# A change to a kernel

A Trainium2 kernel in raw Bass. Each change is traced through the code before it is run; then its result is given, and at the end why.

## The inputs

From the reference program:

~~~python
kernel_name = 'mk_prb_d1_jaxref_r4_9bbe10'
~~~

The reference program's inputs, by name, type and shape:

~~~text
L0_attn_x: float32 [2, 2048, 512]
L0_attn_Wq: float32 [512, 512]
L0_attn_bq: float32 [512]
L0_attn_Wk: float32 [512, 64]
L0_attn_bk: float32 [64]
L0_attn_Wv: float32 [512, 64]
L0_attn_bv: float32 [64]
L0_attn_Wo: float32 [512, 512]
L0_attn_bo: float32 [512]
L0_ffn_gate_w: float32 [512, 8]
L0_ffn_w_gate: float32 [8, 512, 352]
L0_ffn_w_up: float32 [8, 512, 352]
L0_ffn_w_down: float32 [8, 352, 512]
L0_ffn_sw_gate: float32 [512, 704]
L0_ffn_sw_up: float32 [512, 704]
L0_ffn_sw_down: float32 [704, 512]
~~~

## The kernel

This version passes the check below. Parts that the changes do not touch are left out, as marked.

~~~python
from contextlib import ExitStack
import concourse.bass as bass
from concourse import mybir
from concourse.alu_op_type import AluOpType as ALU
ACT = mybir.ActivationFunctionType
AX = mybir.AxisListType
F32 = mybir.dt.float32
F32R = mybir.dt.float32r
BF16 = mybir.dt.bfloat16
I32 = mybir.dt.int32
P = 128
MASKED = -3.0e38
EPS = 1e-5
def layer_kernel(nc, x, Wq, bq, Wk, bk, Wv, bv, Wo, bo, gate_w, w_gate, w_up, w_down,
                 sw_gate, sw_up, sw_down, out):
    B, T, D = x.shape
    E, _, H = w_gate.shape
    HS = sw_gate.shape[1]
    KV = Wk.shape[1]
    DH = 32
    NKV = KV // DH
    TILES = B * T // P
    DK = D // P
    HC = -(-H // P)
# ... lines 25 to 27 left out
    SLOT_TILES = 2 * B * T // P + E
    HG = P // DH
    GROUPS = D // P
    QB = 512
    NQB = T // QB
    KT = T // P
    SCALE = float(DH) ** -0.5
    KROWS = 3 * DH
    QROWS = KROWS + 2
# ... lines 37 to 46 left out
    slot_d = dram("slot_token_scratch", (SLOT_TILES * P, 1), I32)
# ... lines 48 to 55 left out
    def wait(eng, sem, value):
        if not isinstance(value, int) or value > 0:
            eng.wait_ge(sem, value)
    def wait_apart(eng, sem, value, passed):
        if not isinstance(value, int) or value > 0:
            eng.wait_ge(sem, value)
            eng.sem_inc(passed, 1)
    outer = ExitStack()
    with outer:
        def keep(name, shape, dt=F32):
            return outer.enter_context(nc.sbuf_tensor(name, shape, dt))
        ident = keep("ident", [P, P])
        ident16 = keep("ident16", [P, P], BF16)
        below16 = keep("masked_above_diagonal", [P, P], BF16)
        above16 = keep("masked_below_diagonal", [P, P], BF16)
# ... lines 71 to 76 stand in the diff
            def sb(name, shape, dt=F32):
                return ctx.enter_context(nc.sbuf_tensor(name, shape, dt))
            def pb(name, shape, dt=F32):
                return ctx.enter_context(nc.psum_tensor(name, shape, dt))
            def sem(name):
                return ctx.enter_context(nc.semaphore(name))
            raw_in = sb("raw_in", [P, DK, C_END])
            raw_gu = sb("raw_gu", [P, DK, 2 * HS])
            raw_dn = sb("raw_dn", [P, SC, D])
            in_h, in_l = sb("in_h", [P, DK, C_END], F32R), sb("in_l", [P, DK, C_END], F32R)
            gu_h, gu_l = sb("gu_h", [P, DK, 2 * HS], F32R), sb("gu_l", [P, DK, 2 * HS], F32R)
# ... lines 88 to 95 left out
            seed = sb("seed", [P, 1], I32)
            newton = sb("newton", [P, 3, 3])
            xn = sb("xn", [P, D])
            xT_h, xT_l = sb("xT_h", [P, DK, P], F32R), sb("xT_l", [P, DK, P], F32R)
            q_sb = sb("q_sb", [P, D])
# ... lines 101 to 109 stand in the diff
            p_x = pb("p_x", [P, DK, P])
            p_q = pb("p_q", [P, D])
# ... lines 112 to 114 left out
            p_g, p_u = p_gu[:, 0:2, 0:HS // 2], p_gu[:, 2:4, 0:HS // 2]
# ... lines 116 to 121 left out
            x_loaded, xr_loaded, xr_ready = sem("x_loaded"), sem("xr_loaded"), sem("xr_ready")
            ln_step, xn_done = sem("ln_step"), sem("xn_done")
# ... lines 124 to 137 stand in the diff
                    body(t)
                body(TILES - 2)
# ... lines 140 to 209 left out
            def _(act):
                act.wait_ge(w_loaded[0], 64)
                act.activation(in_h[:], raw_in[:], ACT.Copy).then_inc(w_hi, 1)
                def xT_hi(t):
                    act.wait_ge(xT_done, t + 1)
                    wait(act, qkv_done, t)
                    wait(act, gu_done, t)
                    act.activation(xT_h[:], p_x[:], ACT.Copy).then_inc(xTh_done, 1)
                xT_hi(0)
                act.wait_ge(w_loaded[1], 32)
                act.activation(gu_h[:], raw_gu[:], ACT.Copy).then_inc(w_hi, 1)
                act.wait_ge(w_loaded[2], 32)
                act.activation(dn_h[:, 0:SC - 1, :], raw_dn[:, 0:SC - 1, :], ACT.Copy).then_inc(w_hi, 1)
                act.activation(dn_h[0:S_REST, SC - 1, :], raw_dn[0:S_REST, SC - 1, :], ACT.Copy).then_inc(w_hi, 1)
                def body(t):
                    before, here, after = has(t)
                    if before:
                        act.wait_ge(hT_done, t)
                        act.activation(hT_h[:], p_hT[:, 0:SC, :], ACT.Copy).then_inc(hTh_done, 1)
# ... lines 229 to 236 stand in the diff
                    if after:
                        xT_hi(t + 1)
                steps(act, body)
            @block.vector
            def _(dve):
                def normalise(t):
                    base = LN_STEPS * t
                    n = 0
                    def done(ins):
                        nonlocal n
                        n += 1
                        ins.then_inc(ln_step, 1)
                        dve.wait_ge(ln_step, base + n)
                    dve.wait_ge(x_loaded, 16 * (t + 1))
                    done(dve.bn_stats(stats[:], xs[:]))
                    dve.sem_inc(passed, 1)
                    done(dve.bn_aggr(mean_var[:], stats[:]))
                    done(dve.tensor_scalar_add(ve[:], mean_var[:, 1:2], EPS))
                    done(dve.tensor_scalar(seed[:], ve[:].bitcast(I32), 1, None, ALU.logical_shift_right))
                    done(dve.tensor_scalar(seed[:], seed[:], -1.0, float(0x5F3759DF), ALU.mult, ALU.add))
                    y = seed[:].bitcast(F32)
                    for i in range(3):
                        done(dve.scalar_tensor_tensor(out=newton[:, i, 0:1], in0=y, scalar=y, in1=ve[:],
                                                      op0=ALU.mult, op1=ALU.mult))
                        done(dve.tensor_scalar(newton[:, i, 1:2], newton[:, i, 0:1], -0.5, 1.5, ALU.mult, ALU.add))
                        done(dve.tensor_tensor(newton[:, i, 2:3], newton[:, i, 1:2], y, ALU.mult))
                        y = newton[:, i, 2:3]
                    assert n == LN_STEPS
                    wait(dve, xT_done, t)
                    wait(dve, xn_stored, 16 * t)
                    dve.tensor_scalar(xn[:], xs[:], mean_var[:, 0:1], y, ALU.subtract, ALU.mult).then_inc(xn_done, 1)
# ... lines 268 to 283 left out
                def body(t):
# ... lines 285 to 288 left out
                    if here:
                        dve.wait_ge(qkv_done, t + 1)
                        wait(dve, kT_done, t)
                        dve.tensor_tensor(k_raw[:], p_kv[:, 0:KV].rearrange("p (g d) -> p g d", g=NKV),
                                          bias[:, C_KV:C_KV + KV].rearrange("p (g d) -> p g d", g=NKV),
                                          ALU.add).then_inc(k_split, 1)
                        dve.tensor_tensor(v_all[:, bass.ds(t, 1), :], p_kv[:, KV:2 * KV].unsqueeze(1),
                                          bias[:, C_KV + KV:C_GATE].unsqueeze(1), ALU.add)
                        dve.tensor_copy(logits[:, bass.ds(t, 1), :], p_kv[:, 2 * KV:2 * KV + E].unsqueeze(1))
                        dve.wait_ge(k_split, 4 * t + 1)
                        dve.tensor_copy(k_aug[:, :, 0:DH], k_raw[:]).then_inc(k_split, 1)
                        dve.tensor_copy(k_aug[:, :, DH:2 * DH], k_raw[:]).then_inc(k_split, 1)
                        dve.wait_ge(k_split, 4 * t + 3)
                        dve.tensor_tensor(k_aug[:, :, 2 * DH:3 * DH], k_raw[:], k_aug[:, :, 0:DH],
                                          ALU.subtract).then_inc(k_split, 1)
                        wait(dve, q_stored, 16 * t)
                        dve.tensor_tensor(q_sb[:], p_q[:], bias[:, 0:D], ALU.add).then_inc(qkv_out, 1)
                    if after:
# ... lines 307 to 323 stand in the diff
                        if not (isinstance(t, int) and t < 2):
                            dve.wait_ge(y_stored, 16 * (t - 1))
                        dve.tensor_tensor(y_sb[:], p_dn[:], xr[:], ALU.add).then_inc(y_done, 1)
                steps(dve, body)
            @block.tensor
            def _(pe):
                def product(dst, lhs, rhs, chunks, k_rows=None):
                    n, last = 0, 3 * chunks - 1
                    for c in range(chunks):
                        rows = P if k_rows is None or c < chunks - 1 else k_rows
                        for a, b in ((0, 0), (0, 1), (1, 0)):
                            ins = pe.matmul(dst, lhs[a][0:rows, c, :], rhs[b](c, rows), start=(n == 0),
                                            stop=(n == last))
                            n += 1
                    return ins
                def transpose_x(t):
                    pe.wait_ge(xn_done, t + 1)
                    wait(pe, xTl_done, t)
                    for c in range(DK):
                        ins = pe.transpose(p_x[:, c, :], xn[:, c * P:(c + 1) * P], ident[:])
# ... lines 344 to 348 left out
                def body(t):
# ... lines 350 to 359 left out
                    if before:
                        pe.wait_ge(h_done, t)
                        for c in range(SC):
                            ins = pe.transpose(p_hT[:, c, :], h[:, c * P:(c + 1) * P], ident[:])
                        ins.then_inc(hT_done, 1)
                    if here:
                        if isinstance(t, int) and t == 0:
                            pe.wait_ge(w_lo, 2)
                        for n in range(4):
                            if n == 2:
                                wait(pe, hTl_done, t)
                            ins = product(p_gu[:, n, 0:HS // 2], (xT_h, xT_l),
# ... lines 372 to 374 left out
                        for g in range(NKV):
                            ins = pe.transpose(p_kT[:, g, :], k_aug[:, g, :].bitcast(F32), ident[:])
# ... lines 377 to 387 left out
        with ExitStack() as ctx:
            def sb(name, shape, dt=F32):
                return ctx.enter_context(nc.sbuf_tensor(name, shape, dt))
            def sem(name):
                return ctx.enter_context(nc.semaphore(name))
            rank = sb("rank", [P, E])
            earlier = sb("earlier", [P, P])
# ... lines 395 to 401 stand in the diff
            chosen = sb("chosen", [P, 2, TILES, E])
            both = sb("both", [P, TILES, E])
# ... lines 404 to 407 left out
            cnt = sb("cnt", [P, 4, E])
            cnt_i = sb("cnt_i", [P, 2, E], I32)
# ... lines 410 to 421 stand in the diff
            @block.gpsimd
            def _(pool):
# ... lines 424 to 427 left out
                pool.iota(token[:], [[P, TILES]], base=0, channel_multiplier=1).then_inc(made, 1)
                pool.memset(ones[:], 1.0).then_inc(made, 1)
                pool.memset(zeros[:], 0.0).then_inc(made, 1)
                pool.memset(zero_slots[:], 0).then_inc(made, 1)
                pool.wait_ge(made, 6)
                pool.affine_select(out=earlier[:], in_=ones[:], pattern=[[1, P]], compare_op=ALU.is_gt, fill=0.0,
# ... lines 434 to 445 stand in the diff
                act.activation(score[:], tmp[:], ACT.Exp).then_inc(exp_done, 1)
            @block.tensor
            def _(pe):
# ... lines 449 to 451 left out
                pe.matmul(p_whole[:], ones[:], both[:], start=True, stop=True).then_inc(counted, 1)
            @block.vector
            def _(dve):
                n = 0
                def done(ins):
                    nonlocal n
                    n += 1
                    ins.then_inc(step, 1)
                    dve.wait_ge(step, n)
# ... lines 461 to 483 left out
                done(dve.tensor_tensor(within[:], within[:], p_within[:], ALU.add))
# ... lines 485 to 487 left out
                done(dve.tensor_scalar(cnt[:, 0, :], cnt_i[:, 1, :], float(P), None, ALU.mult))
                done(dve.tensor_tensor_scan(cnt[:, 1, :], cnt[:, 0, :], zeros[:, 0:E], 0.0, ALU.add, ALU.add))
                done(dve.tensor_tensor(cnt[:, 2, :], cnt[:, 1, :], cnt[:, 0, :], ALU.subtract))
                done(dve.tensor_tensor(within[:], within[:],
                                       cnt[:, 2, :].unsqueeze(1).to_broadcast([P, TILES, E]), ALU.add))
                for c in range(2):
                    done(dve.tensor_tensor(tmp[:], chosen[:, c], within[:], ALU.mult))
                    done(dve.tensor_reduce(slot_f[:, c, :], tmp[:], AX.X, ALU.add))
                done(dve.tensor_copy(slot_of[:], slot_f[:]))
# ... lines 497 to 503 stand in the diff
                                                  in1=owner[:, e - 1, :], op0=ALU.is_ge, op1=ALU.add))
                done(dve.tensor_copy(expert_of[:], owner[:, E - 2, :]))
        with ExitStack() as ctx:
            def sb(name, shape, dt=F32):
                return ctx.enter_context(nc.sbuf_tensor(name, shape, dt))
            def sem(name):
                return ctx.enter_context(nc.semaphore(name))
            UNITS = B * GROUPS
            k_next = sb("k_next", [QROWS, T], F32R)
            k_cur = sb("k_cur", [QROWS, T], F32R)
            v_cur = sb("v_cur", [P, KT, DH])
            ones = sb("ones_v", [P, DH])
            q_raw = sb("q_raw", [P, 2, 4, P])
            q_aug = sb("q_aug", [P, 2, 4, HG, QROWS], F32R)
            q_stack = sb("q_stack", [QROWS, 2, HG, T], F32R)
# ... lines 519 to 525 stand in the diff
            p_o = ctx.enter_context(nc.psum_tensor("p_o", [P, QB], F32))
            p_sum = ctx.enter_context(nc.psum_tensor("p_sum", [P, QB], F32))
            rows_set, k_loaded, kv_cur = sem("rows_set"), sem("k_loaded"), sem("kv_cur")
            q_loaded = [sem("q_loaded0"), sem("q_loaded1")]
            split_step, q_split = sem("split_step"), sem("q_split")
# ... lines 531 to 537 stand in the diff
                            for qb in range(NQB)]
                first = [[("t1", qb, h_) for h_ in range(HG)] for qb in range(NQB)]
                last = [[("t2", qb, h_) for h_ in range(HG)] for qb in range(NQB)]
                return [first[qb] + by_block[qb] + [("fin", qb)] + last[qb] for qb in range(NQB)]
            PREP = [a for blk in preparation() for a in blk]
            NUMBER = {}
# ... lines 544 to 547 left out
            STEPS = [(qb, kt) for qb in range(NQB) for kt in range(4 * (qb + 1))]
            NS = len(STEPS)
# ... lines 550 to 581 left out
            def _(sp):
                sp.wait_ge(rows_set, 2)
                sp.dma_start(k_next[0:KROWS, :].bitcast(F32), k_d[:, 0, :]).then_inc(k_loaded, 16)
                def load_q(u, qb):
                    slot = qb % 2
                    wait(sp, q_split, 4 * u + qb - 1)
                    src = q_d.rearrange("t p d -> p t d")[:, bass.ds(u // GROUPS * KT + 4 * qb, 4),
                                                          bass.ds(u % GROUPS * P, P)]
                    sp.dma_start(q_raw[:, slot], src).then_inc(q_loaded[slot], 16)
                def store_o(u, qb):
                    sp.wait_ge(o_ready, 4 * u + qb + 1)
                    dst = at_d[bass.ds(u, 1), :, qb * QB:(qb + 1) * QB].rearrange("a p q -> (a p) q")
                    sp.dma_start(dst, o_sb[:, qb % 2]).then_inc(o_stored[qb % 2], 16)
                for qb in range(NQB):
                    load_q(0, qb)
                def pair(i, work):
                    for half in range(2):
                        u = 2 * i + half
                        if half == 0 and not (isinstance(i, int) and i == UNITS // 2 - 1):
                            sp.wait_ge(kv_cur, 2 * (i + 1))
                            if isinstance(i, int):
                                sp.wait_ge(prep_read, len([a for a in ahead if a[0] != "fin"]))
# ... lines 604 to 635 stand in the diff
                    act.activation(k_cur[0:KROWS, :], k_next[0:KROWS, :].bitcast(F32), ACT.Copy).then_inc(kv_cur, 1)
                    for half in range(2):
                        u = 2 * i + half
                        for s, (qb, kt) in enumerate(STEPS):
                            q0 = q_first(qb, kt)
                            for pr in range(2):
                                act.wait_ge(sc_done, 2 * (NS * u + s) + pr + 1)
                                wait(act, pv_done, NS * u + s - 1)
# ... lines 644 to 649 stand in the diff
                FIN_STEPS = 2
                def atom(u, a):
                    qb = a[1]
                    if a[0] == "fin":
                        base = FIN_STEPS * (4 * u + qb)
                        dve.wait_ge(prep_read, ATOMS * u + NUMBER[("s", qb, HG - 1, 3, qb)] + 1)
                        n = 4 * HG * (qb + 1)
                        dve.tensor_reduce(row_max[:, qb % 2], chunk_max[:, qb % 2, 0:n].rearrange(
                            "p (r c) -> p r c", c=qb + 1), AX.X, ALU.max).then_inc(fin_step, 1)
                        dve.wait_ge(fin_step, base + 1)
                        rows = row_max[:, qb % 2].rearrange("p (h t) -> p t h", h=HG).unsqueeze(3)
                        hi = q_aug[:, qb % 2, :, :, KROWS:KROWS + 1]
                        dve.tensor_scalar(hi, rows, -1.0, None, ALU.mult).then_inc(fin_step, 1)
                        dve.wait_ge(fin_step, base + 2)
                        dve.scalar_tensor_tensor(out=q_aug[:, qb % 2, :, :, KROWS + 1:QROWS], in0=rows, scalar=-1.0,
                                                 in1=hi, op0=ALU.mult, op1=ALU.subtract).then_inc(max_done, 1)
                        return
                    n = NUMBER[a]
                    dve.wait_ge(prep_made, ATOMS * u + n + 1)
                    bank = p_prep[:, n % 2]
                    if a[0] == "s":
                        _, qb, h_, qt, c = a
                        at = (h_ * 4 + qt) * (qb + 1) + c
                        keys = 512 if c < qb else (qt + 1) * P
                        dve.tensor_reduce(chunk_max[:, qb % 2, at:at + 1], bank[:, 0:keys], AX.X,
                                          ALU.max).then_inc(prep_read, 1)
                    else:
                        _, qb, h_ = a
                        r0, r1 = (0, KROWS) if a[0] == "t1" else (KROWS, QROWS)
                        dve.tensor_copy(q_stack[r0:r1, par(u), h_, qb * QB:(qb + 1) * QB],
                                        bank[r0:r1, :]).then_inc(prep_read, 1)
                parity = {"of": 0}
                def par(u):
                    return parity["of"]
                def beside_step(u, half, atoms):
# ... lines 685 to 697 stand in the diff
                for a in ahead:
                    parity["of"] = 0
                    atom(0, a)
                def pair(i, work):
                    wait(dve, pv_done, NS * 2 * i)
                    dve.tensor_copy(v_cur[:], v_all[:, bass.ds(2 * i // GROUPS * KT, KT),
                                                    bass.ds(i % NKV * DH, DH)]).then_inc(kv_cur, 1)
# ... lines 705 to 713 stand in the diff
                def atom(u, half, ahead_by, a):
                    if a[0] == "fin":
                        return
                    n, qb, slot, par = NUMBER[a], a[1], a[1] % 2, (half + ahead_by) % 2
                    u = u + ahead_by
                    wait(pe, prep_read, ATOMS * u + n - 1)
                    bank = p_prep[:, n % 2]
                    if a[0] == "s":
                        _, qb, h_, qt, c = a
                        pe.wait_ge(prep_read, ATOMS * u + NUMBER[("t1", qb, h_)] + 1)
                        keys = keys_of(half, ahead_by) if keys_from is None else keys_from
                        q0 = qb * QB + qt * P
                        lhs = q_stack[0:KROWS, par, h_, q0:q0 + P]
                        if c < qb:
                            ins = pe.matmul(bank[:, 0:512], lhs, keys[0:KROWS, c * 512:(c + 1) * 512], start=True,
                                            stop=True)
                        else:
                            pe.matmul(bank[:, 0:(qt + 1) * P], lhs, keys[0:KROWS, c * 512:c * 512 + (qt + 1) * P],
                                      start=True, stop=False)
                            ins = pe.matmul(bank[:, qt * P:(qt + 1) * P], ident16[:], below16[:], start=False,
                                            stop=True)
                    else:
                        _, qb, h_ = a
                        if a[0] == "t1":
                            pe.wait_ge(q_split, 4 * u + qb + 1)
                            rows = KROWS
                        else:
                            pe.wait_ge(max_done, 4 * u + qb + 1)
                            rows = QROWS
                        for qt in range(4):
                            ins = pe.transpose(bank[0:rows, qt * P:(qt + 1) * P],
                                               q_aug[:, slot, qt, h_, 0:rows].bitcast(F32), ident[:])
                        if a[0] == "t2" and h_ == HG - 1:
                            ins.then_inc(prep_made, 1)
                            pe.wait_ge(prep_made, ATOMS * u + n + 1)
# ... lines 749 to 782 stand in the diff
                for a in ahead:
                    atom(0, 0, 0, a)
                keys_from = None
                def pair(i, work):
# ... lines 787 to 802 stand in the diff
                return ctx.enter_context(nc.sbuf_tensor(name, shape, dt))
            def pb(name, shape):
                return ctx.enter_context(nc.psum_tensor(name, shape, F32))
            def sem(name):
                return ctx.enter_context(nc.semaphore(name))
            w_gu = sb("w_gu", [P, E, DK, 2, H])
            w_dn = sb("w_dn", [P, E, HC, D])
            slot_token = sb("slot_token", [P, SLOT_TILES], I32)
# ... lines 811 to 819 stand in the diff
            p_x = pb("p_xr", [P, DK, P])
            p_g, p_u = pb("p_gr", [P, 512]), pb("p_ur", [P, 512])
            p_hT = pb("p_hTr", [P, HC, P])
            p_y = pb("p_yr", [P, D])
            w_loaded, slots_loaded, padded = sem("w_loaded_r"), sem("slots_loaded"), sem("padded")
# ... lines 825 to 834 stand in the diff
                body(1, 1)
                with eng.Fori(1, SLOT_TILES // 2 - 1) as i:
# ... lines 837 to 877 left out
            def _(act):
                def body(t, k):
                    before, here, after = has(t)
                    if here and isinstance(t, int) and t == 0:
                        act.wait_ge(xT_done, 1)
                        act.activation(xT[:], p_x[:], ACT.Copy).then_inc(xT_out, 1)
                    if before:
                        act.wait_ge(hT_done, t)
                        act.activation(hT[:], p_hT[:], ACT.Copy).then_inc(hT_out, 1)
# ... lines 887 to 893 stand in the diff
                    if before:
                        act.wait_ge(y_out, t)
# ... lines 896 to 899 left out
            def _(dve):
                dve.wait_ge(padded, 1)
# ... lines 902 to 916 stand in the diff
                            dve.wait_ge(y_stored, 16 * (t - 1))
# ... lines 918 to 920 left out
            def _(pe):
                def transpose_x(t, k):
                    pe.wait_ge(gathered[k], 16 * (t // 2 + 1))
                    wait(pe, xT_out, t)
                    for c in range(DK):
                        ins = pe.transpose(p_x[:, c, :], xg[:, k, c * P:(c + 1) * P], ident[:])
                    ins.then_inc(xT_done, 1)
                def expert(t):
                    pe.sem_inc(passed_pe, 1)
                    return pe.value_load(expert_of[0:1, bass.ds(t, 1)], min_val=0, max_val=E - 1)
                transpose_x(0, 0)
                def body(t, k):
                    before, here, after = has(t)
                    if before:
                        pe.wait_ge(h_done, t)
                        for c in range(HC):
                            ins = pe.transpose(p_hT[:, c, :], h[:, c * P:(c + 1) * P], ident[:])
                        ins.then_inc(hT_done, 1)
                    if here:
# ... lines 940 to 942 left out
                        for n, dst in enumerate((p_g, p_u)):
                            for c in range(DK):
                                w = w_gu[:, bass.ds(e, 1), c, n, :].rearrange("p a n -> p (a n)")
                                ins = pe.matmul(dst[:, 0:H], xT[:, c, :], w, start=(c == 0), stop=(c == DK - 1))
# ... lines 947 to 949 left out
                    if before:
# ... lines 951 to 954 left out
                        for c in range(HC):
                            r = P if c < HC - 1 else H_REST
                            w = w_dn[0:r, bass.ds(e, 1), c, :].rearrange("p a n -> p (a n)")
                            ins = pe.matmul(p_y[:], hT[0:r, c, :], w, start=(c == 0), stop=(c == HC - 1))
                        ins.then_inc(y_done, 1)
                both_slots(pe, body, SLOT_TILES)
        with ExitStack() as ctx:
            def sb(name, shape, dt=F32):
                return ctx.enter_context(nc.sbuf_tensor(name, shape, dt))
            def sem(name):
                return ctx.enter_context(nc.semaphore(name))
# ... lines 966 to 1067 left out
~~~

## The check

Each version is built for the chip and then run in the instruction-level simulator with its race detector on. The run must end, and the outputs must be finite and agree with the reference within bounds. A version can fail by a data race, a semaphore race, a deadlock, NaN or inf, wrong values, a read of memory that it has not written, or a refusal by the build. The simulator fills memory that was never written with NaN and refuses most reads of bytes that still belong to an earlier tile.

## Change 1, to the kernel above

~~~diff
--- before.py
+++ after.py
@@ -71,6 +71,8 @@
         logits = keep("logits", [P, TILES, E])
         v_all = keep("v_all", [P, TILES, KV])
         slot_of = keep("slot_of", [P, 2, TILES], I32)
+        token = keep("token", [P, TILES], I32)
+        row_i = keep("row_i", [P, 2, 2, TILES], I32)
         weight_of = keep("weight_of", [P, 2, TILES])
         expert_of = keep("expert_of", [P, SLOT_TILES], I32)
         with ExitStack() as ctx:
@@ -101,9 +103,7 @@
             k_raw = sb("k_raw", [P, NKV, DH])
             k_aug = sb("k_aug", [P, NKV, KROWS], F32R)
             k_sb = sb("k_sb", [KROWS, NKV, P], F32R)
-            eg = sb("eg", [P, HS])
-            sig = sb("sig", [P, HS])
-            gs = sb("gs", [P, HS])
+            act_g = sb("act_g", [P, HS])
             h = sb("h", [P, SC * P])
             hT_h, hT_l = sb("hT_h", [P, SC, P], F32R), sb("hT_l", [P, SC, P], F32R)
             y_sb = sb("y_sb", [P, D])
@@ -124,14 +124,13 @@
             xT_done, xTh_done, xTl_done = sem("xT_done"), sem("xTh_done"), sem("xTl_done")
             qkv_done, qkv_out, k_split = sem("qkv_done"), sem("qkv_out"), sem("k_split")
             kT_done, kT_out = sem("kT_done"), sem("kT_out")
-            gu_done, eg_done, h_step, h_done = sem("gu_done"), sem("eg_done"), sem("h_step"), sem("h_done")
+            gu_done, silu_done, h_done = sem("gu_done"), sem("silu_done"), sem("h_done")
             hT_done, hTh_done, hTl_done = sem("hT_done"), sem("hTh_done"), sem("hTl_done")
             dn_done, y_done = sem("dn_done"), sem("y_done")
             passed = sem("passed")
             xn_stored, q_stored, k_stored, y_stored = (sem("xn_stored"), sem("q_stored"), sem("k_stored"),
                                                        sem("y_stored"))
             LN_STEPS = 14
-            H_STEPS = 3
             def steps(eng, body):
                 body(0)
                 with eng.Fori(1, TILES - 2) as t:
@@ -229,8 +228,8 @@
                     if here:
                         act.wait_ge(gu_done, t + 1)
                         wait(act, h_done, t)
-                        act.activation(eg[:].rearrange("p (a n) -> p a n", a=2), p_g, ACT.Exp,
-                                       scale=-1.0).then_inc(eg_done, 1)
+                        act.activation(act_g[:].rearrange("p (a n) -> p a n", a=2), p_g,
+                                       ACT.Silu).then_inc(silu_done, 1)
                         act.wait_ge(kT_done, t + 1)
                         wait(act, k_stored, 16 * t)
                         act.activation(k_sb[:], p_kT, ACT.Copy).then_inc(kT_out, 1)
@@ -307,17 +306,10 @@
                         normalise(t + 1)
                         xT_lo(t + 1)
                     if here:
-                        def done(ins, n):
-                            ins.then_inc(h_step, 1)
-                            dve.wait_ge(h_step, H_STEPS * t + n)
-                        dve.wait_ge(eg_done, t + 1)
-                        done(dve.tensor_scalar_add(sig[:], eg[:], 1.0), 1)
-                        done(dve.reciprocal(sig[:], sig[:]), 2)
-                        done(dve.tensor_tensor(gs[:].rearrange("p (a n) -> p a n", a=2), p_g,
-                                               sig[:].rearrange("p (a n) -> p a n", a=2), ALU.mult), 3)
+                        dve.wait_ge(silu_done, t + 1)
                         wait(dve, hT_done, t)
                         dve.tensor_tensor(h[:, 0:HS].rearrange("p (a n) -> p a n", a=2), p_u,
-                                          gs[:].rearrange("p (a n) -> p a n", a=2), ALU.mult).then_inc(h_done, 1)
+                                          act_g[:].rearrange("p (a n) -> p a n", a=2), ALU.mult).then_inc(h_done, 1)
                     if before:
                         dve.wait_ge(dn_done, t)
                         dve.wait_ge(xr_ready, t)
@@ -395,7 +387,6 @@
             ones = sb("ones", [P, P])
             zeros = sb("zeros", [P, TILES])
             tile_start = sb("tile_start", [P, SLOT_TILES])
-            token = sb("token", [P, TILES], I32)
             score = sb("score", [P, TILES, E])
             tmp = sb("tmp", [P, TILES, E])
             left = sb("left", [P, TILES, E])
@@ -410,12 +401,11 @@
             owner = sb("owner", [P, E, SLOT_TILES])
             slot_f = sb("slot_f", [P, 2, TILES])
             zero_slots = sb("zero_slots", [P, SLOT_TILES], I32)
-            row_i = sb("row_i", [P, 2, 2, TILES], I32)
             p_within = ctx.enter_context(nc.psum_tensor("p_within", [P, TILES, E], F32))
             p_whole = ctx.enter_context(nc.psum_tensor("p_whole", [P, TILES, E], F32))
             made, step, exp_done, counted = sem("made"), sem("step"), sem("exp_done"), sem("counted")
             score_ready, both_ready = sem("score_ready"), sem("both_ready")
-            slots_ready, cleared, scattered = sem("slots_ready"), sem("cleared"), sem("scattered")
+            cleared = sem("cleared")
             def over_e(ap):
                 return ap.unsqueeze(2).to_broadcast([P, TILES, E])
             block = ctx.enter_context(nc.Block())
@@ -434,12 +424,6 @@
                                    base=0, channel_multiplier=-1).then_inc(made, 1)
                 pool.dma_start(slot_d.rearrange("(p t) o -> p (t o)", p=P), zero_slots[:]).then_inc(cleared, 16)
                 pool.wait_ge(cleared, 16)
-                pool.wait_ge(slots_ready, 1)
-                for c in range(2):
-                    for t in range(TILES):
-                        pool.indirect_dma_start(slot_d, bass.IndirectOffsetOnAxis(row_i[:, 1, c, t:t + 1], 0),
-                                                token[:, t:t + 1], None).then_inc(scattered, 16)
-                pool.wait_ge(scattered, 16 * 2 * TILES)
             @block.scalar
             def _(act):
                 act.wait_ge(score_ready, 1)
@@ -497,7 +481,7 @@
                 done(dve.tensor_scalar(row_i[:, 0], slot_of[:], P.bit_length() - 1, None, ALU.logical_shift_right))
                 done(dve.tensor_scalar(slot_f[:], slot_f[:], float(SLOT_TILES), None, ALU.mult))
                 dve.scalar_tensor_tensor(out=row_i[:, 1], in0=row_i[:, 0], scalar=float(1 - P * SLOT_TILES),
-                                         in1=slot_f[:], op0=ALU.mult, op1=ALU.add).then_inc(slots_ready, 1)
+                                         in1=slot_f[:], op0=ALU.mult, op1=ALU.add)
                 done(dve.tensor_scalar(owner[:, 0, :], tile_start[:], cnt[:, 1, 0:1], None, ALU.is_ge))
                 for e in range(1, E - 1):
                     done(dve.scalar_tensor_tensor(out=owner[:, e, :], in0=tile_start[:], scalar=cnt[:, 1, e:e + 1],
@@ -519,7 +503,9 @@
             chunk_max = sb("chunk_max", [P, 2, 4 * HG * NQB])
             row_max = sb("row_max", [P, 2, 4 * HG])
             probs = sb("probs", [P, 2, HG, QB])
-            inv_sum = sb("inv_sum", [P, QB])
+            o_raw = sb("o_raw", [P, 2, QB])
+            sum_raw = sb("sum_raw", [P, 2, QB])
+            inv_sum = sb("inv_sum", [P, 2, QB])
             o_sb = sb("o_sb", [P, 2, QB])
             p_prep = ctx.enter_context(nc.psum_tensor("p_prep", [P, 2, 512], F32))
             p_sc = ctx.enter_context(nc.psum_tensor("p_sc", [P, HG, QB], F32))
@@ -531,7 +517,8 @@
             prep_made, prep_read = sem("prep_made"), sem("prep_read")
             fin_step, max_done, aug_read = sem("fin_step"), sem("max_done"), sem("aug_read")
             sc_done, exp_done, pv_done = sem("sc_done"), sem("exp_done2"), sem("pv_done")
-            norm_step, o_ready, passed = sem("norm_step"), sem("o_ready"), sem("passed_a")
+            o_out, inv_done, o_ready = sem("o_out"), sem("inv_done"), sem("o_ready")
+            scattered, passed = sem("scattered"), sem("passed_a")
             o_stored = [sem("o_stored0"), sem("o_stored1")]
             def preparation():
                 by_block = [[("s", qb, h_, qt, c) for h_ in range(HG) for qt in range(4) for c in range(qb + 1)]
@@ -604,32 +591,56 @@
                             sp.dma_start(k_next[0:KROWS, :].bitcast(F32), k_d[:, bass.ds(i + 1, 1), :].rearrange(
                                 "r a t -> r (a t)")).then_inc(k_loaded, 16)
                         more = work[half] is not beside_none
+                        if more:
+                            load_q(u + 1, 0)
                         for qb in range(NQB):
-                            if more and qb < NQB:
-                                load_q(u + 1, qb)
+                            if more and qb + 1 < NQB:
+                                load_q(u + 1, qb + 1)
                             store_o(u, qb)
                 units(sp, pair)
                 for s in o_stored:
                     sp.wait_ge(s, 16 * 2 * UNITS)
             @block.gpsimd
             def _(pool):
-                def split(u):
+                def split(u, qb):
+                    slot = qb % 2
+                    pool.wait_ge(q_loaded[slot], 16 * (2 * u + qb // 2 + 1))
+                    wait(pool, aug_read, 4 * u + qb - 1)
+                    pool.sem_inc(passed, 1)
+                    raw = q_raw[:, slot].rearrange("p t (h d) -> p t h d", h=HG)
+                    pool.tensor_copy(q_aug[:, slot, :, :, 0:DH], raw).then_inc(split_step, 1)
+                    pool.tensor_copy(q_aug[:, slot, :, :, 2 * DH:3 * DH], raw).then_inc(split_step, 1)
+                    pool.wait_ge(split_step, 2 * (4 * u + qb + 1))
+                    pool.tensor_tensor(q_aug[:, slot, :, :, DH:2 * DH], raw, q_aug[:, slot, :, :, 0:DH],
+                                       ALU.subtract).then_inc(q_split, 1)
+                def weigh_out(u, qb):
+                    n, slot = 4 * u + qb, qb % 2
+                    pool.wait_ge(inv_done, 4 * (n + 1))
+                    wait(pool, o_stored[slot], 16 * (2 * u + qb // 2))
+                    pool.tensor_tensor(o_sb[:, slot], o_raw[:, slot], inv_sum[:, slot], ALU.mult).then_inc(o_ready, 1)
+                for qb in range(NQB):
+                    split(0, qb)
+                for c in range(2):
+                    for t in range(TILES):
+                        pool.indirect_dma_start(slot_d, bass.IndirectOffsetOnAxis(row_i[:, 1, c, t:t + 1], 0),
+                                                token[:, t:t + 1], None).then_inc(scattered, 16)
+                pool.wait_ge(scattered, 16 * 2 * TILES)
+                with pool.Fori(1, UNITS) as u:
+                    split(u, 0)
                     for qb in range(NQB):
-                        slot = qb % 2
-                        pool.wait_ge(q_loaded[slot], 16 * (2 * u + qb // 2 + 1))
-                        wait(pool, aug_read, 4 * u + qb - 1)
-                        pool.sem_inc(passed, 1)
-                        raw = q_raw[:, slot].rearrange("p t (h d) -> p t h d", h=HG)
-                        pool.tensor_copy(q_aug[:, slot, :, :, 0:DH], raw).then_inc(split_step, 1)
-                        pool.tensor_copy(q_aug[:, slot, :, :, 2 * DH:3 * DH], raw).then_inc(split_step, 1)
-                        pool.wait_ge(split_step, 2 * (4 * u + qb + 1))
-                        pool.tensor_tensor(q_aug[:, slot, :, :, DH:2 * DH], raw, q_aug[:, slot, :, :, 0:DH],
-                                           ALU.subtract).then_inc(q_split, 1)
-                split(0)
-                with pool.Fori(1, UNITS) as u:
-                    split(u)
+                        if qb + 1 < NQB:
+                            split(u, qb + 1)
+                        weigh_out(u - 1, qb)
+                for qb in range(NQB):
+                    weigh_out(UNITS - 1, qb)
             @block.scalar
             def _(act):
+                def take_out(u, qb):
+                    slot = qb % 2
+                    act.wait_ge(pv_done, NS * u + starts[qb + 1])
+                    wait(act, o_ready, 4 * u + qb - 1)
+                    act.activation(o_raw[:, slot], p_o[:], ACT.Copy).then_inc(o_out, 1)
+                    act.activation(sum_raw[:, slot], p_sum[:], ACT.Copy).then_inc(o_out, 1)
                 def pair(i, work):
                     act.wait_ge(k_loaded, 16 * (i + 1))
                     wait(act, pv_done, NS * 2 * i)
@@ -644,6 +655,9 @@
                                 act.activation(probs[:, s % 2, 2 * pr:2 * pr + 2, q0:QB],
                                                p_sc[:, 2 * pr:2 * pr + 2, q0:QB], ACT.Exp,
                                                scale=SCALE).then_inc(exp_done, 1)
+                            if s in starts[1:]:
+                                take_out(u, qb - 1)
+                        take_out(u, NQB - 1)
                 units(act, pair)
             @block.vector
             def _(dve):
@@ -685,13 +699,13 @@
                     for ahead_by, a in atoms:
                         parity["of"] = (half + ahead_by) % 2
                         atom(u + ahead_by, a)
-                def normalise(u, qb):
-                    n = 4 * u + qb
-                    dve.wait_ge(pv_done, NS * u + starts[qb + 1])
-                    dve.reciprocal(inv_sum[:], p_sum[:]).then_inc(norm_step, 1)
-                    dve.wait_ge(norm_step, n + 1)
-                    wait(dve, o_stored[qb % 2], 16 * (2 * u + qb // 2))
-                    dve.tensor_tensor(o_sb[:, qb % 2], p_o[:], inv_sum[:], ALU.mult).then_inc(o_ready, 1)
+                def invert(u, qb, piece):
+                    n, slot, w = 4 * u + qb, qb % 2, QB // 4
+                    if piece == 0:
+                        dve.wait_ge(o_out, 2 * (n + 1))
+                        wait(dve, o_ready, n - 1)
+                    dve.reciprocal(inv_sum[:, slot, piece * w:(piece + 1) * w],
+                                   sum_raw[:, slot, piece * w:(piece + 1) * w]).then_inc(inv_done, 1)
                 dve.memset(k_next[KROWS:QROWS, :].bitcast(F32), 1.0).then_inc(rows_set, 1)
                 dve.memset(k_cur[KROWS:QROWS, :].bitcast(F32), 1.0).then_inc(rows_set, 1)
                 dve.memset(ones[:], 1.0).then_inc(rows_set, 1)
@@ -705,9 +719,16 @@
                     for half in range(2):
                         u = 2 * i + half
                         for s, (qb, kt) in enumerate(STEPS):
-                            beside_step(u, half, work[half][s])
-                            if s + 1 == starts[qb + 1]:
-                                normalise(u, qb)
+                            atoms = work[half][s]
+                            if s in starts[1:]:
+                                cut = [len(atoms) * j // 4 for j in range(5)]
+                                for j in range(4):
+                                    invert(u, qb - 1, j)
+                                    beside_step(u, half, atoms[cut[j]:cut[j + 1]])
+                            else:
+                                beside_step(u, half, atoms)
+                        for j in range(4):
+                            invert(u, NQB - 1, j)
                 units(dve, pair)
             @block.tensor
             def _(pe):
@@ -749,34 +770,33 @@
                             pe.sem_inc(aug_read, 1)
                             return
                     ins.then_inc(prep_made, 1)
-                def scores(u, half, s):
+                def scores(u, half, s, h_):
                     qb, kt = STEPS[s]
                     q0 = q_first(qb, kt)
-                    if kt == 0:
+                    if kt == 0 and h_ == 0:
                         pe.wait_ge(prep_read, ATOMS * u + NUMBER[("t2", qb, HG - 1)] + 1)
-                    for pr in range(2):
-                        wait(pe, exp_done, 2 * (NS * u + s) + pr - 1)
-                        for h_ in (2 * pr, 2 * pr + 1):
-                            diagonal = kt >= 4 * qb
-                            ins = pe.matmul(p_sc[:, h_, q0:QB], k_cur[:, kt * P:(kt + 1) * P],
-                                            q_stack[:, half, h_, qb * QB + q0:(qb + 1) * QB], start=True,
-                                            stop=not diagonal)
-                            if diagonal:
-                                ins = pe.matmul(p_sc[:, h_, q0:q0 + P], ident16[:], above16[:], start=False,
-                                                stop=True)
+                    if h_ % 2 == 0:
+                        wait(pe, exp_done, 2 * (NS * u + s) + h_ // 2 - 1)
+                    diagonal = kt >= 4 * qb
+                    ins = pe.matmul(p_sc[:, h_, q0:QB], k_cur[:, kt * P:(kt + 1) * P],
+                                    q_stack[:, half, h_, qb * QB + q0:(qb + 1) * QB], start=True,
+                                    stop=not diagonal)
+                    if diagonal:
+                        ins = pe.matmul(p_sc[:, h_, q0:q0 + P], ident16[:], above16[:], start=False, stop=True)
+                    if h_ % 2 == 1:
                         ins.then_inc(sc_done, 1)
-                def weigh(u, s):
+                def weigh(u, s, dst, lhs):
                     qb, kt = STEPS[s]
                     q0 = q_first(qb, kt)
-                    pe.wait_ge(exp_done, 2 * (NS * u + s) + 2)
-                    if kt == 0:
-                        wait(pe, o_ready, 4 * u + qb)
-                    first, last = kt == 0, s + 1 == starts[qb + 1]
-                    for dst, lhs in ((p_o, v_cur[:, kt, :]), (p_sum, ones[:])):
-                        for h_ in range(HG):
-                            ins = pe.matmul(dst[h_ * DH:(h_ + 1) * DH, q0:QB], lhs, probs[:, s % 2, h_, q0:QB],
-                                            start=first, stop=last)
-                    ins.then_inc(pv_done, 1)
+                    if dst is p_o:
+                        pe.wait_ge(exp_done, 2 * (NS * u + s) + 2)
+                        if kt == 0:
+                            wait(pe, o_out, 2 * (4 * u + qb))
+                    for h_ in range(HG):
+                        ins = pe.matmul(dst[h_ * DH:(h_ + 1) * DH, q0:QB], lhs, probs[:, s % 2, h_, q0:QB],
+                                        start=(kt == 0), stop=(s + 1 == starts[qb + 1]))
+                    if dst is p_sum:
+                        ins.then_inc(pv_done, 1)
                 keys_from = k_next
                 pe.wait_ge(rows_set, 3)
                 pe.wait_ge(k_loaded, 16)
@@ -787,16 +807,26 @@
                     pe.wait_ge(kv_cur, 2 * (i + 1))
                     for half in range(2):
                         u = 2 * i + half
-                        scores(u, half, 0)
+                        for h_ in range(HG):
+                            scores(u, half, 0, h_)
                         if half == 1 and work[1] is not beside_none:
                             pe.wait_ge(k_loaded, 16 * (i + 2))
                         for s in range(NS):
                             mine = work[half][s]
-                            for ahead_by, a in mine:
-                                atom(u, half, ahead_by, a)
-                            if s + 1 < NS:
-                                scores(u, half, s + 1)
-                            weigh(u, s)
+                            late = s + 1 < NS and STEPS[s + 1][1] == 0
+                            first = HG if s + 1 == NS else 0
+                            gaps = 1 if late else HG + 2 - first
+                            for j in range(first, HG + 2):
+                                if j - first < gaps:
+                                    lo, hi = (len(mine) * (j - first + n) // gaps for n in (0, 1))
+                                    for ahead_by, a in mine[lo:hi]:
+                                        atom(u, half, ahead_by, a)
+                                if j < HG:
+                                    scores(u, half, s + 1, j)
+                                elif j == HG:
+                                    weigh(u, s, p_o, v_cur[:, STEPS[s][1], :])
+                                else:
+                                    weigh(u, s, p_sum, ones[:])
                 units(pe, pair)
         with ExitStack() as ctx:
             def sb(name, shape, dt=F32):
@@ -811,9 +841,7 @@
             index = sb("index", [P, 2], I32)
             xg = sb("xg", [P, 2, D])
             xT = sb("xT", [P, DK, P])
-            eg = sb("eg_r", [P, H])
-            sig = sb("sig_r", [P, H])
-            gs = sb("gs_r", [P, H])
+            act_g = sb("act_gr", [P, H])
             h = sb("h_r", [P, HC * P])
             hT = sb("hT", [P, HC, P])
             ye = sb("ye", [P, D])
@@ -825,10 +853,9 @@
             passed, passed_pe = sem("passed_r"), sem("passed_pe")
             index_set, gathered = sem("index_set"), [sem("gathered0"), sem("gathered1")]
             xT_done, xT_out = sem("xT_done_r"), sem("xT_out_r")
-            gu_done, eg_done, h_step, h_done = sem("gu_done_r"), sem("eg_done_r"), sem("h_step_r"), sem("h_done_r")
+            gu_done, silu_done, h_done = sem("gu_done_r"), sem("silu_done_r"), sem("h_done_r")
             hT_done, hT_out, y_done, y_out, y_stored = (sem("hT_done_r"), sem("hT_out_r"), sem("y_done_r"),
                                                         sem("y_out_r"), sem("y_stored_r"))
-            H_STEPS = 3
             W_DMAS = 4
             def both_slots(eng, body, upto):
                 body(0, 0)
@@ -887,7 +914,7 @@
                     if here:
                         act.wait_ge(gu_done, t + 1)
                         wait(act, h_done, t)
-                        act.activation(eg[:], p_g[:, 0:H], ACT.Exp, scale=-1.0).then_inc(eg_done, 1)
+                        act.activation(act_g[:], p_g[:, 0:H], ACT.Silu).then_inc(silu_done, 1)
                     if after:
                         act.wait_ge(xT_done, t + 2)
                         act.activation(xT[:], p_x[:], ACT.Copy).then_inc(xT_out, 1)
@@ -902,15 +929,9 @@
                 def body(t, k):
                     before, here, after = has(t)
                     if here:
-                        def done(ins, n):
-                            ins.then_inc(h_step, 1)
-                            dve.wait_ge(h_step, H_STEPS * t + n)
-                        dve.wait_ge(eg_done, t + 1)
-                        done(dve.tensor_scalar_add(sig[:], eg[:], 1.0), 1)
-                        done(dve.reciprocal(sig[:], sig[:]), 2)
-                        done(dve.tensor_tensor(gs[:], p_g[:, 0:H], sig[:], ALU.mult), 3)
+                        dve.wait_ge(silu_done, t + 1)
                         wait(dve, hT_done, t)
-                        dve.tensor_tensor(h[:, 0:H], p_u[:, 0:H], gs[:], ALU.mult).then_inc(h_done, 1)
+                        dve.tensor_tensor(h[:, 0:H], p_u[:, 0:H], act_g[:], ALU.mult).then_inc(h_done, 1)
                     if before:
                         dve.wait_ge(y_done, t)
                         if not (isinstance(t, int) and t < 2):
~~~

### Trace

1. The hunks, in order.
 - Persistent `token` and `row_i` move to `keep`.
 - Shared expert: `eg`, `sig`, `gs` become `act_g`. `eg_done` and `h_step` become `silu_done`. ScalarE runs `ACT.Silu` on `p_g`, and VectorE multiplies `p_u` by `act_g`.
 - Routing block: the scatter and `slots_ready` go.
 - Attention: new `o_raw`, `sum_raw` and a two-slot `inv_sum`. New `o_out`, `inv_done` and `scattered`.
 - SP: loads run one block earlier.
 - Pool: `split(u, qb)`, the scatter and `weigh_out`.
 - ScalarE: `take_out`. VectorE: `invert` in four pieces.
 - PE: `scores` per head, `weigh` per destination, atoms spread in gaps.
 - Routed expert: the same Silu change.

2. Silu in the shared expert. ScalarE does `act.wait_ge(gu_done, t + 1)`, `wait(act, h_done, t)`, writes `act_g`, and increments `silu_done`. VectorE waits `silu_done >= t+1`, reads `p_u` and `act_g`, and increments `h_done`. At t=0 there is no earlier reader. At t=1 `h_done >= 1` covers the reader of t=0. The removed `h_step` waits only ordered `sig` and `gs`, which are gone. `h_done` still implies that both PSUM reads are over, since the `p_g` read precedes `silu_done`. The routed pair has the same shape. The Trainium skill lists Silu as an activation function (ScalarE: Activation LUTs), and ScalarE may read PSUM. Value x·sigmoid(x) is unchanged in kind.

3. Moved scatter. Who writes `row_i[:, 1]` and `token` before Pool reads them? `token` is written by Pool's iota, with `pool.wait_ge(made, 6)` after it. `row_i[:, 1]` is written by VectorE, now with no increment. Later VectorE instructions use `done`, and VectorE is strict FIFO. The scatter sits in the next Block, after the routing Block has closed. The Block's closing code is not printed; `expert_of` crosses blocks the same way by value, so the remaining question is only that boundary. Zeroing of `slot_d` is waited by `cleared >= 16`. The scatter ends with `scattered >= 16 * 2 * TILES`, before the routed block loads the slots. Both tensors now outlive the routing context, so their bytes are not reused.

4. Slots of the output chain, n = 4u+qb.
 - `take_out(n)` waits `o_ready >= n-1`, so `weigh_out(n-2)`, the last reader of `o_raw[slot]`, has finished. That one waited `inv_done >= 4(n-1)`, so `sum_raw[slot]` is free too.
 - `invert(n)` waits `o_out >= 2(n+1)` and `o_ready >= n-1`, which frees `inv_sum[slot]`. Pieces are 128 columns each, 4·128 = 512.
 - `weigh_out(n)` waits `inv_done >= 4(n+1)` and `o_stored[slot] >= 16(2u+qb//2)`. For n=2 this is 16, the store of n=0.
 Pool touches only SBUF here, as it must.

5. PSUM. `take_out(u, qb)` waits `pv_done >= NS*u + starts[qb+1]`, incremented on the last `p_sum` matmul; PE matmuls complete in program order, so `p_o` is done too. PE's next first write to `p_o` waits `o_out >= 2(4u+qb)`: at n=1, 2, both copies of n=0. `p_sum` follows on the same queue. No ScalarE/PE overlap in either bank.

6. `scores` waits. Head 0 of step s' waits `exp_done` 2s'-1, which is pair 0 of the previous step. Head 2 waits 2s', pair 1. `sc_done` rises at heads 1 and 3, two per step as before. Every head owns its bank of `p_sc`, and both diagonal matmuls stay in one call.

7. Gap arithmetic. Blocks have 4, 8, 12, 16 steps, so NS=40 and starts are 0, 4, 12, 24, 40. Ordinary s: j 0..5, gaps 6, all atoms spread. s=3, 11, 23: `late`, gaps 1, all atoms before `scores`. s=39: first=4, gaps=2, atoms before each `weigh`. Every atom precedes the `p_sum` increment, so the `pv_done` waits guarding `k_cur` still cover atom reads.

8. Does Pool's new order deadlock? Order: split(u,0), split(u,1), weigh_out(u-1,0), split(u,2), weigh_out(u-1,1), split(u,3), weigh_out(u-1,2), weigh_out(u-1,3). Splits wait `aug_read >= 4u+qb-1`.
 - take_out(u,0) at s=4 needs weigh_out(u-1,2), behind split(u,3), needing t2(u,1). `scores` of s=4 already waits for t2(u,1), so it is done.
 - take_out(u,1) at s=12 needs weigh_out(u-1,3), whose inverts ran at the end of unit u-1.
 - take_out(u,2) at s=24 needs weigh_out(u,0), behind split(u+1,1), needing t2(u,3). That came before `scores` of s=24.
 - take_out(u,3) needs weigh_out(u,1), behind split(u+1,2), needing t2(u+1,0). PE's head-of-unit `scores` precede that unit's atoms and need t2(u+1,0), so it lies in unit u's work. No `o_out` wait stands between s=24 and there.

9. VectorE blocks in `invert` before its atoms at s=4. It needs exp of s=4 and weigh of s=3; PE issues the `scores` of s=4 and that weigh in iteration 3, whose atoms VectorE already served. The same holds at 12 and 24. The last four inverts wait after step 39's atoms.

10. SP order for unit u: load(u+1,0), load(u+1,1), store(u,0), load(u+1,2), store(u,1), load(u+1,3), store(u,2), store(u,3). load(u+1,1) needs split(u,3). load(u+1,2) needs split(u+1,0), which needs t2(u,2). store(u,0) needs weigh_out(u,0), whose two splits use loads already issued. load(u+1,3) needs split(u+1,1), ahead of weigh_out(u,0). No cycle. Each `q_loaded` semaphore has one DMA in flight: load(u+1,0) waits `q_split >= 4u+3`, past the split of (u,2).

11. Ends. Unit 0: Pool does four splits and the scatter first; split(0,3) needs t2(0,1), which no `weigh_out` gates. In the Fori at u=1, `o_stored >= 0` passes. Last unit: the tail runs `weigh_out(UNITS-1, 0..3)` without splits, and SP ends on 16·2·UNITS per slot, matching two stores per unit.

12. Space. Attention grows by 4+4+2 = 10 KiB per partition. With T=2048 its large tiles are `q_stack` 64, `probs` 16, `k_next` and `k_cur` 16, `q_aug` about 12, about 130 KiB with the additions and small tiles, plus the kept tensors. PSUM stays at 8 banks. The first block sheds two [P, HS] tiles against small kept ones.

13. Weighing. No certain fault appears. The riskiest new access is Pool's use of the output slots behind the next unit's splits. The `o_ready >= n-1` waits close its reuse, and the t2 wait at the head of each block's `scores` closes its ordering. What remains is the unprinted Block boundary for `row_i` and simulator support for Silu. The forecast is a pass.

Verdict before the run: it passes the check (chance of passing: 80 in 100).

### Result

The version passed the check.

## Why change 1 passed

A near version deadlocked:

~~~text
DeadlockException: Deadlock detected!
simulate(): machine quiescent with 7 timeline(s) still parked — deadlock:
  Core 0: PL waits for SP, SP waits for PL.
  The program has branches, so an instruction said to be still to come may never run.
  Core 0: PL is stuck at I-1666 (EventSemaphore, just before kernel.py:609): q_loaded1 (Sem144) is 32 and must be >= 48. SP I-1189 (DMACopy, kernel.py:577) would add 16, but comes 1 instruction after I-1187, where SP is stuck; 9 more instructions would add to it.
[cut]
~~~

From that version to this one:

~~~diff
--- before.py
+++ after.py
@@ -592,7 +592,9 @@
                                 "r a t -> r (a t)")).then_inc(k_loaded, 16)
                         more = work[half] is not beside_none
+                        if more:
+                            load_q(u + 1, 0)
                         for qb in range(NQB):
-                            if more and qb < NQB:
-                                load_q(u + 1, qb)
+                            if more and qb + 1 < NQB:
+                                load_q(u + 1, qb + 1)
                             store_o(u, qb)
                 units(sp, pair)
~~~

The riskiest place is the loop between the SP and Pool queues. For unit u+1, Pool runs `split(u, 0)`, then `split(u, qb + 1)` ahead of `weigh_out(u - 1, qb)`. So the output of (u,0) comes only after the splits of (u+1,0) and (u+1,1), and the second needs `load_q` of (u+1,1).

SP runs in program order, and `store_o` of (u,0) waits for `o_ready >= 4u+1`. The passing version issues `load_q(u + 1, 0)` first and then `load_q(u + 1, qb + 1)` before each `store_o(u, qb)` but the last. Both loads are therefore out before SP blocks. They wait only for `q_split >= 4u+3` and `4u+4`, which unit u's own splits supply.

The near version issues `load_q(u + 1, qb)` just before `store_o(u, qb)`. At u=0, SP sends load (1,0) and blocks in the first store. Pool finishes split (1,0) and waits in split (1,1) for `16 * (2*1 + 0 + 1)` = 48 on `q_loaded1`. It holds 32, from loads (0,1) and (0,3). This matches the message: PL needs 48, and the adding DMACopy lies behind SP's stuck instruction. The printed message does not name SP's wait, but it says that SP waits for PL. With load (0,3) landed and load (1,1) not sent, and with the `q_split` counts of loads (1,0) and (1,1) already met by Pool's splits of unit 0, the code leaves `store_o(0, 0)`. The rule comes from the code and the message.

The trace in hindsight. Step 10 decided it: it sets out SP's loads and stores against Pool's splits, its `q_split` count 4u+3 recounts correctly, and so do the splits it names for the later loads, which are the counts 4u+4, 4u+5 and 4u+6. Step 8 adds the `aug_read` and `o_ready` side, also correct. Step 13 ranks Pool's use of the output slots first and leaves out the SP load order, though step 10 had closed it. Step 3 rested on the unprinted Block boundary, and step 13 left simulator support for Silu open. The pass settles both for this check only; the chip is not run. The space estimate in step 12 is settled for the build.

To carry over. When a change puts a consumer's next-unit input work ahead of its current output on one in-order queue, check that the queue which both loads inputs and stores outputs issues every load needed before that output ahead of the store that waits for it.
